# A change to a kernel

A Trainium2 kernel in Tile for eight cores. Each change is traced through the code before it is run; then its result is given, and at the end why.

## The reference

~~~python
import numpy as np
import jax
import jax.numpy as jnp
def _softmax(x, axis=-1):
    return jax.nn.softmax(x, axis=axis)
def _gelu(x):
    return jax.nn.gelu(x, approximate=True)
def _silu(x):
    return jax.nn.silu(x)
def _sigmoid(x):
    return jax.nn.sigmoid(x)
def _layernorm(x, axis=-1, eps=1e-05):
    m = jnp.mean(x, axis=axis, keepdims=True)
    v = jnp.var(x, axis=axis, keepdims=True)
    return (x - m) / jnp.sqrt(v + eps)
def _scatter_add(tgt, idx, src, axis=0):
    return tgt.at[idx].add(src)
def _segment_sum(src, seg, n):
    return jax.ops.segment_sum(src, seg, n)
kernel_name = 'mk_macaron_d1_jaxref_r4_5ff95c'
def setup_float32(seed: int=0):
    np.random.seed(seed)
    _w = jnp.asarray
    def _L0_attn_setup():
        import jax, jax.numpy as jnp
        import numpy as np
        CHUNK = 32
        key = jax.random.key(0)
        ks = jax.random.split(key, 7)
        B, T, D = (4, 2048, 256)
        s = 1.0 / np.sqrt(D)
        return {'x': jax.random.normal(ks[0], (B, T, D), jnp.float32), 'W_q': jax.random.normal(ks[1], (D, D), jnp.float32) * s, 'W_k': jax.random.normal(ks[2], (D, D), jnp.float32) * s, 'W_v': jax.random.normal(ks[3], (D, D), jnp.float32) * s, 'W_g': jax.random.normal(ks[4], (D, D), jnp.float32) * s, 'W_o': jax.random.normal(ks[5], (D, D), jnp.float32) * s, 'log_decay': jax.random.normal(ks[6], (D,), jnp.float32) * 0.1}
    _L0_attn_in = _L0_attn_setup()
    def _L0_ffn_setup():
        import jax, jax.numpy as jnp
        import numpy as np
        B, N, D = (4, 1024, 256)
        E, S, F = (16, 64, 512)
        DO = 256
        EPS = 1e-05
        def _layernorm(x, g, b):
            mu = jnp.mean(x, axis=-1, keepdims=True)
            var = jnp.mean(jnp.square(x - mu), axis=-1, keepdims=True)
            return (x - mu) * jax.lax.rsqrt(var + EPS) * g + b
        key = jax.random.key(0)
        ks = jax.random.split(key, 8)
        d = {'x': jax.random.normal(ks[0], (B, N, D), dtype=jnp.float32), 'norm_g': jnp.ones((D,), jnp.float32), 'norm_b': jnp.zeros((D,), jnp.float32), 'slot_g': jnp.ones((D,), jnp.float32), 'slot_b': jnp.zeros((D,), jnp.float32), 'scale': jnp.ones((1,), jnp.float32), 'slot_embeds': jax.random.normal(ks[1], (E, S, D), jnp.float32) / np.sqrt(D), 'Wg': jax.random.normal(ks[2], (E, D, F), jnp.float32) * np.sqrt(2.0 / (D + F)), 'bg': jnp.zeros((E, F), jnp.float32), 'Wu': jax.random.normal(ks[3], (E, D, F), jnp.float32) * np.sqrt(2.0 / (D + F)), 'bu': jnp.zeros((E, F), jnp.float32), 'Wd': jax.random.normal(ks[4], (E, F, DO), jnp.float32) * np.sqrt(2.0 / (F + DO)), 'bd': jnp.zeros((E, DO), jnp.float32)}
        return d
    _L0_ffn_in = _L0_ffn_setup()
    _d = {'L0_attn_x': _L0_attn_in['x'], 'L0_attn_W_q': _L0_attn_in['W_q'], 'L0_attn_W_k': _L0_attn_in['W_k'], 'L0_attn_W_v': _L0_attn_in['W_v'], 'L0_attn_W_g': _L0_attn_in['W_g'], 'L0_attn_W_o': _L0_attn_in['W_o'], 'L0_attn_log_decay': _L0_attn_in['log_decay'], 'L0_ffn_norm_g': _L0_ffn_in['norm_g'], 'L0_ffn_norm_b': _L0_ffn_in['norm_b'], 'L0_ffn_slot_g': _L0_ffn_in['slot_g'], 'L0_ffn_slot_b': _L0_ffn_in['slot_b'], 'L0_ffn_scale': _L0_ffn_in['scale'], 'L0_ffn_slot_embeds': _L0_ffn_in['slot_embeds'], 'L0_ffn_Wg': _L0_ffn_in['Wg'], 'L0_ffn_bg': _L0_ffn_in['bg'], 'L0_ffn_Wu': _L0_ffn_in['Wu'], 'L0_ffn_bu': _L0_ffn_in['bu'], 'L0_ffn_Wd': _L0_ffn_in['Wd'], 'L0_ffn_bd': _L0_ffn_in['bd']}
    _x0 = _d['L0_attn_x']
    _d['L0_attn_x'] = jax.random.normal(jax.random.fold_in(jax.random.key(0), 1), (4, 2048, 256), dtype=_x0.dtype)
    del _x0
    return _d
def reference_float32(L0_attn_x, L0_attn_W_q, L0_attn_W_k, L0_attn_W_v, L0_attn_W_g, L0_attn_W_o, L0_attn_log_decay, L0_ffn_norm_g, L0_ffn_norm_b, L0_ffn_slot_g, L0_ffn_slot_b, L0_ffn_scale, L0_ffn_slot_embeds, L0_ffn_Wg, L0_ffn_bg, L0_ffn_Wu, L0_ffn_bu, L0_ffn_Wd, L0_ffn_bd):
    def _L0_attn_ref(x, W_q, W_k, W_v, W_g, W_o, log_decay):
        import jax, jax.numpy as jnp
        import numpy as np
        CHUNK = 32
        B, T, D = x.shape
        C = CHUNK
        nc = T // C
        Q = x @ W_q.T
        K = x @ W_k.T
        V = x @ W_v.T
        decay = jax.lax.stop_gradient(jax.nn.sigmoid(log_decay[0]))
        pos = jnp.arange(C, dtype=x.dtype)
        diff = pos[:, None] - pos[None, :]
        mask = jnp.where(diff >= 0, decay ** diff, jnp.zeros((), x.dtype))
        Qc = Q.reshape(B, nc, C, D)
        Kc = K.reshape(B, nc, C, D)
        Vc = V.reshape(B, nc, C, D)
        S = jnp.einsum('bncd,bnkd->bnck', Qc, Kc) * mask
        O = jnp.einsum('bnck,bnkd->bncd', S, Vc).reshape(B, T, D)
        gate = jax.nn.sigmoid(x @ W_g.T)
        out = gate * O @ W_o.T + x
        return out
    def _L0_ffn_ref(x, norm_g, norm_b, slot_g, slot_b, scale, slot_embeds, Wg, bg, Wu, bu, Wd, bd):
        import jax, jax.numpy as jnp
        import numpy as np
        B, N, D = (4, 1024, 256)
        E, S, F = (16, 64, 512)
        DO = 256
        EPS = 1e-05
        def _layernorm(x, g, b):
            mu = jnp.mean(x, axis=-1, keepdims=True)
            var = jnp.mean(jnp.square(x - mu), axis=-1, keepdims=True)
            return (x - mu) * jax.lax.rsqrt(var + EPS) * g + b
        x = _layernorm(x, norm_g, norm_b)
        se = _layernorm(slot_embeds, slot_g, slot_b) * scale
        logits = jnp.einsum('bnd,esd->bnes', x, se)
        dispatch = jax.nn.softmax(logits, axis=1)
        combine = jax.nn.softmax(logits.reshape(x.shape[0], x.shape[1], -1), axis=-1)
        slots = jnp.einsum('bnd,bnes->besd', x, dispatch)
        gate = jax.nn.gelu(jnp.einsum('besd,edf->besf', slots, Wg) + bg[None, :, None, :], approximate=False)
        up = jnp.einsum('besd,edf->besf', slots, Wu) + bu[None, :, None, :]
        eout = jnp.einsum('besf,efo->beso', gate * up, Wd) + bd[None, :, None, :]
        eout = eout.reshape(eout.shape[0], -1, eout.shape[-1])
        return jnp.einsum('bns,bso->bno', combine, eout)
    x = L0_attn_x
    x = x + 0.5 * _L0_ffn_ref(_layernorm(x, axis=-1), L0_ffn_norm_g, L0_ffn_norm_b, L0_ffn_slot_g, L0_ffn_slot_b, L0_ffn_scale, L0_ffn_slot_embeds, L0_ffn_Wg, L0_ffn_bg, L0_ffn_Wu, L0_ffn_bu, L0_ffn_Wd, L0_ffn_bd)
    x = x + _L0_attn_ref(_layernorm(x, axis=-1), L0_attn_W_q, L0_attn_W_k, L0_attn_W_v, L0_attn_W_g, L0_attn_W_o, L0_attn_log_decay)
    x = x + 0.5 * _L0_ffn_ref(_layernorm(x, axis=-1), L0_ffn_norm_g, L0_ffn_norm_b, L0_ffn_slot_g, L0_ffn_slot_b, L0_ffn_scale, L0_ffn_slot_embeds, L0_ffn_Wg, L0_ffn_bg, L0_ffn_Wu, L0_ffn_bu, L0_ffn_Wd, L0_ffn_bd)
    return x
_drawn_inputs = setup_float32
def setup_float32(seed=0):
    import zlib
    import numpy as np
    out = dict(_drawn_inputs(seed))
    spreads = {'L0_ffn_norm_g': (1.0, 0.2),
     'L0_ffn_norm_b': (0.0, 0.1),
     'L0_ffn_slot_g': (1.0, 0.2),
     'L0_ffn_slot_b': (0.0, 0.1),
     'L0_ffn_bg': (0.0, 0.1),
     'L0_ffn_bu': (0.0, 0.1),
     'L0_ffn_bd': (0.0, 0.1)}
    factors = {}
    for name, (base, spread) in spreads.items():
        noise = np.random.default_rng([zlib.crc32(name.encode()), seed]).standard_normal(out[name].shape)
        drawn = base * np.exp(spread * noise) if base else spread * noise
        out[name] = jnp.asarray(drawn.astype(out[name].dtype))
    for name, factor in factors.items():
        out[name] = (out[name] * factor).astype(out[name].dtype)
    return out
def setup_inputs():
    return {k: jnp.asarray(v).astype(jnp.bfloat16) for k, v in setup_float32(0).items()}
def reference(**inputs):
    out = reference_float32(**{k: v.astype(jnp.float32) for k, v in inputs.items()})
    return jax.tree.map(lambda v: v.astype(jnp.bfloat16), out)
~~~

## The kernel

This version passes the check below. Parts that the changes do not touch are left out, as marked.

~~~python
import concourse.bass as bass
import numpy as np
from contextlib import contextmanager
import concourse.tile as tile
from concourse import mybir
from concourse.libnrt import get_dma_mask_from_physical, logical_to_physical_core_id
from concourse.libnrt import PhysicalAddress
ACT = mybir.ActivationFunctionType
OP = mybir.AluOpType
AX = mybir.AxisListType
F32 = mybir.dt.float32
BF = mybir.dt.bfloat16
ENG = mybir.EngineType
D = 256
NT = 8
EPS = 1e-5
HOP = 0.16
LOOK = 0.1
NCH = 8
def input_shard_spec():
    ab = ("core_a", "core_b")
    return {
        "L0_attn_x": (ab, "hbm", None),
        "L0_ffn_Wg": ("hbm", None, None),
        "L0_ffn_Wu": ("hbm", None, None),
        "L0_ffn_Wd": ("hbm", None, None),
        "L0_ffn_bg": ("hbm", None),
        "L0_ffn_bu": ("hbm", None),
        "L0_ffn_bd": ("hbm", None),
    }
def _peer(arm, rank):
    base = arm.logical - arm.logical % 8
    phys = logical_to_physical_core_id(base + rank, arm.node_id_4)
    pa = PhysicalAddress.from_phys(phys)
    mask = get_dma_mask_from_physical(arm.pa.phys, phys)
    return dict(pid=pa.pnc, routing_id=pa.rid, dma_engine_mask=mask)
class _Op:
    __slots__ = ("eng", "fn", "dur", "lat", "deps", "idx", "start", "end", "prio", "succ", "nb")
def _is_ap(v):
    return hasattr(v, "tensor") and hasattr(v, "ap") and hasattr(v, "offset")
# ... lines 41 to 49 left out
    idx = np.zeros(1, dtype=np.int64)
    for st, n in dims[1:]:
        idx = (idx[:, None] + st * np.arange(n)[None, :]).reshape(-1)
    idx = np.unique(idx + off) * sz // 2
    if sz == 4:
        idx = np.concatenate([idx, idx + 1])
    return ap.tensor.name, p0 // 32, (p0 + np_ - 1) // 32, idx
class _Eng:
    def __init__(self, rec, name, real):
        self._r, self._n, self._e = rec, name, real
    def __getattr__(self, m):
        real = getattr(self._e, m)
        def call(*a, **k):
            self._r.record(self._n, m, real, a, k)
        return call
class _Rec:
    def __init__(self, tc):
        nc = tc.nc
        self.tc = tc
        self.ops = []
        self.last = {}
        self._grp = None
        self.V = _Eng(self, "DVE", nc.vector)
        self.S = _Eng(self, "ACT", nc.scalar)
        self.P = _Eng(self, "POOL", nc.gpsimd)
        self.T = _Eng(self, "PE", nc.tensor)
        self.Y = _Eng(self, "SP", nc.sync)
    def _state(self, name):
        if name not in self.last:
            self.last[name] = ({}, {})
        return self.last[name]
# ... lines 81 to 84 left out
        name, q0, q1, idx = b
        wr, rd = self._state(name)
# ... lines 87 to 98 left out
    def op(self, eng, fn, reads=(), writes=(), dur=0.1, lat=0.0, nb=0):
        o = _Op()
        o.eng, o.fn, o.dur, o.lat, o.nb = eng, fn, dur, lat, nb
        o.deps, o.idx, o.succ = set(), len(self.ops), []
        self.ops.append(o)
        for r in reads:
            self._touch(o, r, False)
        for w in writes:
            self._touch(o, w, True)
        o.deps.discard(o.idx)
        return o
# ... lines 110 to 169 left out
    def group(self):
        self._grp = []
        yield
        g, self._grp = self._grp, None
        def go():
            for c in g:
                c[0]()
        self.op("PE", go, [r for c in g for r in c[1]], [w for c in g for w in c[2]],
                sum(c[3] for c in g), g[-1][4])
    @staticmethod
    def _hop(o, q):
        if o.nb:
            return 0.0
        if o.eng == q.eng:
            return 0.0 if o.eng == "PE" else 0.13
        return HOP + o.lat
    def schedule(self):
# ... lines 187 to 198 left out
        free = {}
        left = [len(o.deps) for o in ops]
        avail = {}
        ready = {}
        for o in ops:
            if not left[o.idx]:
                ready.setdefault(o.eng, []).append((0.0, o.idx))
        done = 0
        order = []
        dma = 0.0
        while done < len(ops):
            best = None
            for e, lst in ready.items():
                if not lst:
                    continue
                f = free.get(e, 0.0)
                t = max(f, min(r for r, _ in lst))
                if best is None or t < best[0]:
                    best = (t, e)
            t, e = best
            lst = ready[e]
            cand = [(-ops[i].prio, i, r) for r, i in lst if r <= t + LOOK]
            _, i, r = min(cand)
            t = max(t, r)
            lst.remove((r, i))
# ... lines 224 to 227 left out
            if o.nb:
                dma = max(dma, o.end + 0.7) + o.nb / 345e3
                fin = dma + (0.9 if e in ("SP", "ACT") else 0.1)
            order.append(i)
            done += 1
# ... lines 233 to 238 left out
        self.est = max(o.end for o in ops)
        return order
    def run(self):
        order = self.schedule()
        E = ENG
        with self.tc.manual_schedule(engines={E.PE, E.Activation, E.DVE, E.Pool, E.SP}):
            for i in order:
                self.ops[i].fn()
def kernel(tc, ins, outs):
    with tc.sbuf_pool(name="const", bufs=1) as cp, \
         tc.psum_pool(name="ps", bufs=1) as pp:
        _body(tc, ins, outs, cp, pp)
def _body(tc, ins, outs, cp, pp):
    nc = tc.nc
    ins = {k: v[:] for k, v in ins.items()}
    out = outs[0][:]
    slsend = [cp.tile([128, 4, 130], mybir.dt.int32, name="slsend")] * 2
    slrecv = [cp.tile([128, 4, 130], mybir.dt.int32, name=f"slrecv{k}") for k in range(2)]
    eown = [cp.tile([128, 4, 256], BF, name="eown")] * 2
    erecv = [cp.tile([128, 4, 256], BF, name=f"erecv{k}") for k in range(2)]
    orecv = cp.tile([128, NCH, 7, NT // NCH, 256], BF, name="orecv")
    osend = cp.tile([128, NT, D], BF, name="sb")
    wTh = [cp.tile([128, 516], mybir.dt.int32, name=f"wTh{k}") for k in range(2)]
    with tc.collective(
        replica_groups=[list(range(8))],
        shared_outs=[t[:] for t in slrecv + erecv] + [orecv[:], wTh[0][:]],
        sems=7 + NCH,
    ) as cc:
        R = _Rec(tc)
        _main(tc, nc, R, ins, out, cp, pp, cc, list(cc.sems),
              slsend, slrecv, eown, erecv, orecv, osend, wTh)
        R.run()
def _main(tc, nc, R, ins, out, cp, pp, cc, sems, slsend, slrecv, eown, erecv, orecv, osend, wTh):
    V, S, P, T, Y = R.V, R.S, R.P, R.T, R.Y
    rots = {}
    def rot(name, shape, dt, n):
        if name not in rots:
            rots[name] = [[cp.tile(shape, dt, name=f"{name}{k}") for k in range(n)], 0]
        r = rots[name]
        r[1] += 1
        return r[0][(r[1] - 1) % n]
    def const(name, shape, dt):
        return cp.tile(shape, dt, name=name)
    ps = pp.tile([128, 8, 512], F32, name="ps")
    def bank(b, lo=0, hi=512):
        return ps[:, b, lo:hi]
    def bank2(b):
        return ps[:, b:b + 2, :].rearrange("p b c -> p (b c)")
    def bankh(b, lo=0, hi=1024):
        return ps[:, b, :].bitcast(BF)[:, lo:hi]
    qn = {}
    def quarter(b):
        q = qn.get(b, 0)
        qn[b] = q + 1
        return bankh(b, (q % 4) * 256, (q % 4) * 256 + 256)
    def swap(dst, src, sem):
        box = {}
        def send():
            for arm in tc.SwitchCoreId([ENG.Pool], n=128):
                rank = arm.logical % 8
                to = _peer(arm, rank ^ 1)
                cc.remote_dma(dst, src, remote_sem=sem, **to)
                box["inc"] = bin(to["dma_engine_mask"]).count("1")
        def wait():
            cc.wait_inc(sem, box["inc"], acquire=[dst])
        s = R.op("POOL", send, [src], [], 0.5, 0.0, src.nbytes())
        w = R.op("POOL", wait, [src], [dst], 0.05)
        w.deps.add(s.idx)
        return s
    xb = const("xb", [128, NT, D], BF)
    xv = ins["L0_attn_x"].flatten_outer_dims().rearrange("(i p) d -> p i d", p=128)
    for lo, hi in ((0, 2), (2, 5), (5, 8)):
        Y.dma_start(xb[:, lo:hi, :], xv[:, lo:hi, :])
    rows = const("rows", [128, 4, D], BF)
    scl = const("scl", [128, 1], BF)
    S.dma_start(scl[:], ins["L0_ffn_scale"].unsqueeze(0).broadcast_to([128, 1]))
    for k, nm in ((0, "slot_g"), (2, "norm_g"), (3, "norm_b"), (1, "slot_b")):
        S.dma_start(rows[:, k, :], ins["L0_ffn_" + nm].unsqueeze(0).broadcast_to([128, D]))
    sb = osend
    sev = ins["L0_ffn_slot_embeds"].flatten_outer_dims()
    def load_se():
        pid = nc.sync.partition_id()
        own = nc.sync.snap((pid % 2) * 512)
        nc.sync.dma_start(sb[:, 0:4, :],
                          sev[bass.ds(own, 512), :].rearrange("(i p) d -> p i d", p=128))
    R.op("SP", load_se, [], [sb[:, 0:4]], 1.5, 0.0, 262144)
    ldt = const("ldt", [128, 1], BF)
    Y.dma_start(ldt[:], ins["L0_attn_log_decay"][0:1].unsqueeze(0).broadcast_to([128, 1]))
    gbr = const("gbr", [4, 128], BF)
    for q, nm in enumerate(["norm_g", "norm_b"]):
        Y.dma_start(gbr[2 * q:2 * q + 2, :], ins["L0_ffn_" + nm].rearrange("(k p) -> k p", p=128))
    bdt = const("bdt", [128, 4, D], BF)
    bdv = ins["L0_ffn_bd"].rearrange("(j e) d -> e j d", e=2)
    for e in range(2):
        Y.dma_start(bdt[64 * e:64 * e + 64], bdv[e:e + 1].broadcast_to([64, 4, D]))
    bgu = const("bgu", [128, 2, 4, 128], BF)
    P.memset(bgu[:], 0.0)
    wat = {}
    for nm in ["W_q", "W_k", "W_v", "W_g", "W_o"]:
        wat[nm] = const("n" + nm, [128, 2, D], BF)
        Y.dma_start(wat[nm][:], ins["L0_attn_" + nm].rearrange("(k p) d -> p k d", p=128))
    for q, nm in enumerate(["bg", "bu"]):
        Y.dma_start(bgu[0:8, q], ins["L0_ffn_" + nm].rearrange("(j e) (f p) -> (e f) j p", e=2, p=128))
    wg = const("wg", [128, 8, 2, 512], BF)
    wu = const("wu", [128, 8, 2, 512], BF)
    wd = const("wd", [128, 4, 4, 2, 256], BF)
    ident = const("ident", [128, 128], BF)
    def mk_ident():
        g = nc.gpsimd
        g.memset(ident[:], 1.0)
        g.affine_select(out=ident[:], in_=ident[:], compare_op=OP.is_equal, fill=0.0, base=0,
                        pattern=[[-1, 128]], channel_multiplier=1)
    R.op("POOL", mk_ident, [], [ident[:]], 0.5)
    mhalf = const("mhalf", [128, NT], F32)
    P.memset(mhalf[:], -0.5)
# ... lines 354 to 357 left out
    def mk_sel():
        g = nc.gpsimd
        g.memset(sel[:], 1.0)
        g.affine_select(out=sel[:], in_=sel[:], compare_op=OP.is_ge, fill=0.0, base=0,
                        pattern=[[1, 512]], channel_multiplier=-64)
        g.affine_select(out=sel[:], in_=sel[:], compare_op=OP.is_ge, fill=0.0, base=63,
                        pattern=[[-1, 512]], channel_multiplier=64)
    R.op("POOL", mk_sel, [], [sel[:]], 2.0)
    def stats(srcs, a, b):
        k = len(srcs)
        st = rot("bn", [128, 4, 6], F32, 8)
        mv = rot("mv", [128, 4, 2], F32, 8)
        r = rot("r", [128, 4], F32, 8)
        t = rot("rst", [128, 4], F32, 8)
        for q, s_ in enumerate(srcs):
            V.bn_stats(st[:, q, :], s_)
            V.bn_aggr(mv[:, q, :], st[:, q, :])
        P.tensor_scalar(t[:, 0:k], mv[:, 0:k, 1], a, b, op0=OP.mult, op1=OP.add)
        P.tensor_tensor(r[:, 0:k], t[:, 0:k], mhalf[:, 0:k], op=OP.pow)
        return mv, r
    sclf = const("sclf", [128, 1], F32)
    V.tensor_copy(sclf[:], scl[:])
    GN = const("GN", [128, D], F32)
    GB = const("GB", [128, D], F32)
    BN = const("BN", [128, 258], F32)
    tb = rot("lc", [128, 1024], BF, 2)[:, 0:512].bitcast(F32)
    sg = const("sg", [128, 4], F32)
    Dm = [const(f"Dm{k}", [128, NT, 512], BF) for k in range(2)]
    P.memset(BN[:, 128:129], 0.0)
    V.scalar_tensor_tensor(GN[:], in0=rows[:, 0, :], scalar=sclf[:], in1=rows[:, 2, :],
                           op0=OP.mult, op1=OP.mult)
    V.scalar_tensor_tensor(GB[:], in0=rows[:, 0, :], scalar=sclf[:], in1=rows[:, 3, :],
                           op0=OP.mult, op1=OP.mult)
    V.tensor_reduce(sg[:, 0:1], GB[:], axis=AX.X, op=OP.add)
    V.tensor_scalar(sg[:, 1:2], sg[:, 0:1], -1.0, None, op0=OP.mult)
    V.scalar_tensor_tensor(tb[:, 0:256], in0=rows[:, 1, :], scalar=sclf[:], in1=rows[:, 3, :],
                           op0=OP.mult, op1=OP.mult)
    V.tensor_reduce(sg[:, 2:3], tb[:, 0:256], axis=AX.X, op=OP.add)
    V.scalar_tensor_tensor(tb[:, 0:256], in0=rows[:, 1, :], scalar=sclf[:], in1=rows[:, 2, :],
                           op0=OP.mult, op1=OP.mult)
    V.tensor_scalar(BN[:, 0:128], tb[:, 0:128], tb[:, 255:256], None, op0=OP.subtract)
    V.tensor_scalar(BN[:, 129:257], tb[:, 128:256], tb[:, 255:256], None, op0=OP.subtract)
    wv = [w[:, 0:512].bitcast(BF).rearrange("p (k s) -> p k s", k=2) for w in wTh]
    cv = [w[:, 512:516].bitcast(F32) for w in wTh]
    wD = const("wD", [128, 2, 512], BF)
    jk = const("jk", [128, D], BF)
    def se_group(lo, n, mv, r):
        u = Dm[0][:, lo:lo + n, :].bitcast(F32)
        t = Dm[1][:].rearrange("p a b -> p (a b)")[:, lo * 516:(lo + n) * 516].bitcast(F32) \
            .rearrange("p (a b) -> p a b", b=258)
        sm = rot("sm", [128, 4, 4], F32, 2)
        for q in range(n):
            V.scalar_tensor_tensor(u[:, q, :], in0=sb[:, lo + q, :], scalar=mv[:, q, 0:1], in1=GN[:],
                                   op0=OP.subtract, op1=OP.mult)
        V.scalar_tensor_tensor(sm[:, 1, 0:n], in0=u[:, :, 255], scalar=-1.0, in1=r[:, 0:n],
                               op0=OP.mult, op1=OP.mult)
        for q in range(n):
            S.activation(t[:, q, :].rearrange("p (a b) -> p a b", b=129)[:, :, 0:128],
                         u[:, q, :].rearrange("p (a b) -> p a b", b=128), ACT.Identity,
                         scale=r[:, q:q + 1], bias=sm[:, 1, q:q + 1])
        for q in range(n):
            V.tensor_tensor_reduce(out=jk[:], in0=sb[:, lo + q, :], in1=GB[:], scale=1.0, scalar=0.0,
                                   op0=OP.mult, op1=OP.add, accum_out=sm[:, 0, q:q + 1])
        V.scalar_tensor_tensor(sm[:, 2, 0:n], in0=mv[:, 0:n, 0], scalar=sg[:, 1:2], in1=sm[:, 0, 0:n],
                               op0=OP.mult, op1=OP.add)
        V.tensor_tensor(sm[:, 3, 0:n], sm[:, 2, 0:n], r[:, 0:n], op=OP.mult)
        V.tensor_scalar(cv[1][:, lo:lo + n], sm[:, 3, 0:n], sg[:, 2:3], None, op0=OP.add)
        V.tensor_scalar(t[:, :, 128], sm[:, 3, 0:n], sg[:, 2:3], None, op0=OP.add)
        for q in range(n):
            i = lo + q
            wl = rot("wl", [128, D], BF, 2)
            P.tensor_tensor(wl[:], t[:, q, 0:256], BN[:, 0:256], op=OP.add)
            pt = quarter(7)
            for k in range(2):
                T.transpose(pt[:, k * 128:(k + 1) * 128], wl[:, k * 128:(k + 1) * 128], ident[:])
            S.copy(wv[1][:, :, i * 128:(i + 1) * 128], pt.rearrange("p (k s) -> p k s", k=2))
    x1 = const("x1", [128, NT, D], F32)
    xT = const("xT", [128, NT, 2, 128], BF)
    CT = const("CT", [128, NT, 8, 128], BF)
    negm = const("negm", [128, NT], F32)
    csum = const("csum", [128, NT], F32)
    crec = const("crec", [128, NT], F32)
    run = const("run", [128, 1024], BF)
    def ffn_in(i, src, mv, r, q, pt, lb, ct_copy):
        V.tensor_scalar(
            xh[:, i, :].rearrange("p (a b) -> p a b", b=129)[:, :, 0:128],
            src.rearrange("p (a b) -> p a b", b=128),
            mv[:, q, 0:1], r[:, q:q + 1], op0=OP.subtract, op1=OP.mult)
        for k in range(2):
            T.transpose(pt[:, k * 128:(k + 1) * 128], xh[:, i, k * 128:(k + 1) * 128], ident[:])
        S.copy(xT[:, i].rearrange("p k s -> p (k s)"), pt)
        L = bank2(lb)
        for h in range(2):
            with R.group():
                for k in range(2):
                    T.matmul(L[:, h * 512:(h + 1) * 512], lhsT=xT[:, i, k, :],
                             rhs=wv[h][:, k, :], start=(k == 0), stop=(k == 1))
        lc = run if i == 0 else rot("lc", [128, 1024], BF, 2)
        V.tensor_scalar(lc[:], L, -1.0, None, op0=OP.mult, op1=OP.min,
                        accum_out=negm[:, i:i + 1])
        C = rot("C", [128, 1024], BF, 3)
        S.activation(C[:], L, ACT.Exp, bias=negm[:, i:i + 1], accum_out=csum[:, i:i + 1])
        if i:
            V.tensor_tensor(run[:], run[:], lc[:], op=OP.min)
        dst = CT[:, i].rearrange("p t n -> p (t n)")
        for ct, lo, n, copies in ct_copy:
            for st in range(lo, lo + n):
                T.transpose(ct[:, (st - lo) * 128:(st - lo + 1) * 128],
                            C[:, st * 128:(st + 1) * 128], ident[:])
            for eng, a, b in copies:
                eng(dst[:, a:b], ct[:, a - lo * 128:b - lo * 128])
    dum = const("dum", [128, 2], F32)
    def ffn_mid(f):
        rr = rot("rr", [128, NT], F32, 2)
        rB = rot("rB", [128, NT], BF, 2)
        rS = rot("rS", [128, NT], F32, 2)
        for h in range(2):
            pt = bankh(4, h * 512, h * 512 + 512)
            hs = slice(4 * h, 4 * h + 4)
            for q in range(4):
                st = 4 * h + q
                T.transpose(pt[:, q * 128:(q + 1) * 128], run[:, st * 128:(st + 1) * 128], ident[:])
            V.tensor_reduce(rS[:, hs], pt.rearrange("p (t n) -> p t n", t=4), axis=AX.X, op=OP.min)
            V.tensor_tensor(rB[:, hs], rS[:, hs], cv[h], op=OP.add)
            for q in range(4):
                T.matmul(ps[0:1, 5, q * 128:(q + 1) * 128] if h == 0 else ps[0:1, 6, q * 128:(q + 1) * 128],
                         lhsT=rB[:, 4 * h + q:4 * h + q + 1], rhs=ident[:], start=True, stop=True)
            (V.tensor_copy if h == 0 else S.copy)(wD[0:1, h, :], ps[0:1, 5 + h, :])
        V.tensor_copy(rr[:], rB[:])
        nd = 0
        for h in range(2):
            for g in range(4):
                L = bank2((0, 2, 6)[nd % 3])
                nd += 1
                for q in range(2):
                    i = 2 * g + q
                    with R.group():
                        T.matmul(L[:, q * 512:(q + 1) * 512], lhsT=xT[:, i, 0, :],
                                 rhs=wv[h][:, 0, :], start=True, stop=False)
                        T.matmul(L[:, q * 512:(q + 1) * 512], lhsT=xT[:, i, 1, :],
                                 rhs=wD[:, h, :], start=False, stop=True)
                S.activation(Dm[h][:, 2 * g:2 * g + 2, :].rearrange("p q s -> p (q s)"), L, ACT.Exp)
            if h == 0:
                for j in range(4):
                    acc = bank(4 + j % 2)
                    with R.group():
                        for i in range(NT):
                            T.matmul(acc[:, 0:257], lhsT=Dm[0][:, i, j * 128:(j + 1) * 128],
                                     rhs=xh[:, i, 0:257], start=(i == 0), stop=(i == NT - 1))
                    V.tensor_copy(slsend[f][:, j, 0:128].bitcast(BF).rearrange("p (a b) -> p a b", b=128),
                                  acc[:, 0:258].rearrange("p (a b) -> p a b", b=129)[:, :, 0:128])
                    sc = slsend[f][:, j, 128:130].bitcast(F32)
                    V.tensor_copy(sc[:, 0:1], acc[:, 128:129])
                    V.tensor_copy(sc[:, 1:2], rr[:, j:j + 1])
                swap(slrecv[f][:], slsend[f][:], sems[f])
        rv = slrecv[f][:, :, 128:130].bitcast(F32)
        mn = rot("mn", [128, 4], F32, 2)
        V.tensor_tensor(mn[:], rr[:, 4:8], rv[:, :, 1], op=OP.min)
        ee = rot("ee", [128, 2, 4], F32, 2)
        V.tensor_tensor(ee[:, 0], mn[:], rr[:, 4:8], op=OP.subtract)
        V.tensor_tensor(ee[:, 1], mn[:], rv[:, :, 1], op=OP.subtract)
        S.activation(ee[:], ee[:], ACT.Exp)
        S.activation(dum[:, 0:1], ee[:, 0, 0:1], ACT.Gelu)
        R.ops[-1].dur = 1.4
        t1 = [(rot("C", [128, 1024], BF, 3) if j < 3 else rot("lc", [128, 1024], BF, 2))[:, 0:516].bitcast(F32)
              for j in range(4)]
        sl = [rot("sl", [128, D], BF, 4) for _ in range(4)]
        for j in range(4):
            S.activation(t1[j].rearrange("p (a b) -> p a b", b=129)[:, :, 0:128],
                         slrecv[f][:, j, 0:128].bitcast(BF).rearrange("p (a b) -> p a b", b=128),
                         ACT.Copy, scale=ee[:, 1, j:j + 1])
            V.tensor_tensor(t1[j][:, 128:129], ee[:, 1, j:j + 1], rv[:, j, 0:1], op=OP.mult)
        for j in range(4):
            acc = bank(4 + j)
            with R.group():
                for i in range(NT):
                    T.matmul(acc[:, 0:257], lhsT=Dm[1][:, i, j * 128:(j + 1) * 128],
                             rhs=xh[:, i, 0:257], start=(i == 0), stop=(i == NT - 1))
            v = t1[j]
            V.scalar_tensor_tensor(v[:, 0:257], in0=acc[:, 0:257], scalar=ee[:, 0, j:j + 1],
                                   in1=v[:, 0:257], op0=OP.mult, op1=OP.add)
            den = rot("den", [128, 1], F32, 4)
            V.reciprocal(den[:], v[:, 128:129])
            V.tensor_scalar(sl[j][:].rearrange("p (a b) -> p a b", b=128),
                            v.rearrange("p (a b) -> p a b", b=129)[:, :, 0:128],
                            den[:], None, op0=OP.mult)
        for j in range(4):
            pt = quarter(3)
            for k in range(2):
                T.transpose(pt[:, k * 128:(k + 1) * 128], sl[j][:, k * 128:(k + 1) * 128], ident[:])
            sT = rot("sT", [128, 2, 128], BF, 3)
            V.tensor_scalar(sT[:, 0, :], pt[:, 0:128], gbf[:, 0:1], gbf[:, 2:3],
                            op0=OP.mult, op1=OP.add)
            S.activation(sT[:, 1, :], pt[:, 128:256], ACT.Identity, scale=gbf[:, 1:2], bias=gbf[:, 3:4])
            b0 = 0 if j % 2 == 0 else 4
            for g, w_ in ((0, wg), (1, wu)):
                dst = bank(b0 + g)
                with R.group():
                    T.matmul(dst, lhsT=bgu[:, g, j, :], rhs=sel[:], start=True, stop=False)
                    for e in range(2):
                        for ft in range(4):
                            c0 = e * 256 + ft * 64
                            for k in range(2):
                                T.matmul(dst[:, c0:c0 + 64],
                                         lhsT=w_[:, 2 * j + e, k, ft * 128:(ft + 1) * 128],
                                         rhs=sT[:, k, e * 64:(e + 1) * 64],
                                         start=False, stop=(e == 1 and ft == 3 and k == 1))
            gl = rot("gl", [128, 512], BF, 2)
            S.activation(gl[:], bank(b0), ACT.Gelu)
            hh = rot("hh", [128, 4, 2, 64], BF, 2)
            V.tensor_tensor(hh[:].rearrange("p f e s -> p e f s"),
                            bank(b0 + 1).rearrange("p (e f s) -> p e f s", e=2, f=4),
                            gl[:].rearrange("p (e f s) -> p e f s", e=2, f=4), op=OP.mult)
            db = (2, 6, 2, 7)[j]
            with R.group():
                for ft in range(4):
                    for e in range(2):
                        T.matmul(ps[64 * e:64 * e + 64, db, 0:256], lhsT=hh[:, ft, e, :],
                                 rhs=wd[:, j, ft, e, :], start=(ft == 0), stop=(ft == 3),
                                 tile_position=(0, 64 * e))
            V.tensor_tensor(eown[f][:, j, :], bank(db, 0, 256), bdt[:, j, :], op=OP.add)
            if j == 2:
                swap(erecv[f][:, 0:3], eown[f][:, 0:3], sems[2 + f])
            if j == 3:
                swap(erecv[f][:, 3:4], eown[f][:, 3:4], sems[4 + f])
        S.activation(dum[:, 1:2], gl[:, 0:1], ACT.Tanh)
        R.ops[-1].dur = 1.4
        V.reciprocal(crec[:], csum[:])
        V.tensor_scalar(crec[:], crec[:], 0.5, None, op0=OP.mult)
    def combine(f, i, b, split):
        acc = bank(b, 0, 256)
        def part(sts):
            with R.group():
                for st in sts:
                    src = eown[f] if st >= 4 else erecv[f]
                    T.matmul(acc, lhsT=CT[:, i, st, :], rhs=src[:, st % 4, :],
                             start=(st == 4), stop=(st == 3))
        if split:
            part((4, 5, 6))
            part((7,))
            part((0, 1, 2))
            part((3,))
        else:
            part((4, 5, 6, 7, 0, 1, 2, 3))
        return acc
    for g in range(2):
        mv, r = stats([sb[:, 2 * g + q, :] for q in range(2)], 1.0, EPS)
        se_group(2 * g, 2, mv, r)
    xch = swap(wTh[0][:], wTh[1][:], sems[6])
    P.memset(wg[:, 0, 0, 0:1], 0.0)
    R.ops[-1].deps.add(xch.idx)
    wgv = ins["L0_ffn_Wg"].rearrange("e (k p) f -> p e k f", p=128)
    wuv = ins["L0_ffn_Wu"].rearrange("e (k p) f -> p e k f", p=128)
    first_w = len(R.ops)
    for e in range(8):
        Y.dma_start(wg[:, e], wgv[:, e])
        Y.dma_start(wu[:, e], wuv[:, e])
        Y.dma_start(wd[:, e // 2, :, e % 2, :],
                    ins["L0_ffn_Wd"][e].rearrange("(f p) o -> p f o", p=128))
    for n_, o in enumerate(R.ops[first_w:]):
        if n_:
            o.deps.add(first_w + n_ - 1)
    xs = []
    for g in range(4):
        xs.append(stats([xb[:, 2 * g + q, :] for q in range(2)], 1.0 + EPS, EPS * EPS))
    for h in range(2):
        P.tensor_copy(wD[:, h, :], wv[h][:, 1, :])
    for i in range(NT):
        mv, r = xs[i // 2]
        ffn_in(i, xb[:, i, :], mv, r, i % 2, quarter(4), 2 * (i % 2),
               [(bankh(5 + i % 2), 0, 8, [(S.copy, 0, 768), (V.tensor_copy, 768, 1024)])])
    gbf = const("gbf", [128, 4], F32)
    pt = quarter(7)
    T.transpose(pt[:, 0:4], gbr[:], ident[0:4, 0:4])
    V.tensor_copy(gbf[:], pt[:, 0:4])
    Am = const("Am", [128, 2, D], BF)
    for it in range(2):
        pa = bank(7, it * 256, it * 256 + 256)
        with R.group():
            for o in range(2):
                T.matmul(pa, lhsT=wat["W_q"][:, o, it * 128:(it + 1) * 128],
                         rhs=wat["W_k"][:, o, :], start=(o == 0), stop=(o == 1))
        S.copy(Am[:, it, :], pa)
    wTt = {}
    for n_, nm in enumerate(["W_v", "W_g", "W_o"]):
        wTt[nm] = const("t" + nm, [128, 2, D], BF)
        pt = bankh(7, (n_ % 2) * 512, (n_ % 2) * 512 + 512)
        for it in range(2):
            for o in range(2):
                T.transpose(pt[:, it * 256 + o * 128:it * 256 + (o + 1) * 128],
                            wat[nm][:, o, it * 128:(it + 1) * 128], ident[:])
        S.copy(wTt[nm][:].rearrange("p k d -> p (k d)"), pt)
    mask = const("mask", [128, 4, 32], F32)
    dif = const("dif", [128, 32], F32)
# ... lines 652 to 655 left out
    def mk_dif():
        for b in range(4):
            nc.gpsimd.iota(dif[32 * b:32 * b + 32, :], pattern=[[1, 32]], base=0,
                           channel_multiplier=-1, allow_small_or_imprecise_dtypes=True)
    R.op("POOL", mk_dif, [], [dif[:]], 0.6)
    S.activation(dec[:], ldt[:], ACT.Tanh, scale=0.5)
    V.tensor_scalar(dec[:], dec[:], 0.5, 0.5, op0=OP.mult, op1=OP.add)
    V.tensor_scalar(dps[:], dif[:], 0.0, None, op0=OP.max)
    V.tensor_scalar(dif[:], dif[:], 0.0, 0.5, op0=OP.is_ge, op1=OP.mult)
    P.tensor_tensor(pw[:], dec[:].broadcast_to([128, 32]), dps[:], op=OP.pow)
    R.ops[-1].deps.update(o.idx for o in R.ops[xch.idx:-1] if o.eng == "PE")
    P.tensor_tensor(pw[:], pw[:], dif[:], op=OP.mult)
    for b in range(4):
        P.tensor_copy(mask[32 * b:32 * b + 32, b, :], pw[32 * b:32 * b + 32, :])
    ffn_mid(0)
    def first(i, b, split):
        acc = combine(0, i, b, split)
        V.scalar_tensor_tensor(x1[:, i, :], in0=acc, scalar=crec[:, i:i + 1],
                               in1=xb[:, i, :], op0=OP.mult, op1=OP.add)
    def attn_tile(i):
        if i >= 5:
            first(i, 4, False)
        mv, r = stats([x1[:, i, :]], 1.0, EPS)
        y = rot("y", [128, D], BF, 3)
        V.tensor_scalar(y[:], x1[:, i, :], mv[:, 0, 0:1], r[:, 0:1],
                        op0=OP.subtract, op1=OP.mult)
        P.tensor_tensor(x1[:, i, :], x1[:, i, :], y[:], op=OP.add)
        pt = bankh(6, 512, 768)
        for k in range(2):
            T.transpose(pt[:, k * 128:(k + 1) * 128], y[:, k * 128:(k + 1) * 128], ident[:])
        yT = rot("yT", [128, 2, 128], BF, 3)
        S.copy(yT[:].rearrange("p k s -> p (k s)"), pt)
# ... lines 688 to 732 left out
    TPC = NT // NCH
    ov = out.flatten_outer_dims().rearrange("(r i p) d -> p r i d", r=8, i=NT, p=128)
    def gather(c):
        lo, hi = c * TPC, (c + 1) * TPC
        pl, ph = lo - LAG * TPC, hi - LAG * TPC
        def go():
            for arm in tc.SwitchCoreId([ENG.Pool, ENG.SP], n=128):
                rank = arm.logical % 8
                if rank == 0:
# ... lines 742 to 747 left out
                    if pl >= 0:
                        cc.wait_inc(sems[7 + c - LAG], tot, acquire=[orecv[:, c - LAG]])
                        for i in range(pl, ph):
                            nc.sync.dma_start(ov[:, 1:8, i], orecv[:, c - LAG, :, i - pl])
# ... lines 752 to 756 left out
    LAG = 2
# ... lines 758 to 766 left out
~~~

## The check

Each version is built for the chip and then run in the instruction-level simulator with its race detector on. The run must end, and the outputs must be finite and agree with the reference within bounds. A version can fail by a data race, a semaphore race, a deadlock, NaN or inf, wrong values, a read of memory that it has not written, or a refusal by the build. The simulator fills memory that was never written with NaN and refuses most reads of bytes that still belong to an earlier tile. Tile gives a tile its slot at its first write; tiles of one tag take their slots in the order in which the code first writes them, while other ready work may be reordered; a deadlock over slots is found when the kernel is built.

## Change 1, to the kernel above

~~~diff
--- before.py
+++ after.py
@@ -258,17 +258,17 @@
     erecv = [cp.tile([128, 4, 256], BF, name=f"erecv{k}") for k in range(2)]
     orecv = cp.tile([128, NCH, 7, NT // NCH, 256], BF, name="orecv")
     osend = cp.tile([128, NT, D], BF, name="sb")
-    wTh = [cp.tile([128, 516], mybir.dt.int32, name=f"wTh{k}") for k in range(2)]
+    wTa = cp.tile([128, 8, 129], mybir.dt.int32, name="wTa")
     with tc.collective(
         replica_groups=[list(range(8))],
-        shared_outs=[t[:] for t in slrecv + erecv] + [orecv[:], wTh[0][:]],
+        shared_outs=[t[:] for t in slrecv + erecv] + [orecv[:], wTa[:]],
         sems=7 + NCH,
     ) as cc:
         R = _Rec(tc)
         _main(tc, nc, R, ins, out, cp, pp, cc, list(cc.sems),
-              slsend, slrecv, eown, erecv, orecv, osend, wTh)
+              slsend, slrecv, eown, erecv, orecv, osend, wTa)
         R.run()
-def _main(tc, nc, R, ins, out, cp, pp, cc, sems, slsend, slrecv, eown, erecv, orecv, osend, wTh):
+def _main(tc, nc, R, ins, out, cp, pp, cc, sems, slsend, slrecv, eown, erecv, orecv, osend, wTa):
     V, S, P, T, Y = R.V, R.S, R.P, R.T, R.Y
     rots = {}
     def rot(name, shape, dt, n):
@@ -318,10 +318,9 @@
     sev = ins["L0_ffn_slot_embeds"].flatten_outer_dims()
     def load_se():
         pid = nc.sync.partition_id()
-        own = nc.sync.snap((pid % 2) * 512)
-        nc.sync.dma_start(sb[:, 0:4, :],
-                          sev[bass.ds(own, 512), :].rearrange("(i p) d -> p i d", p=128))
-    R.op("SP", load_se, [], [sb[:, 0:4]], 1.5, 0.0, 262144)
+        own = nc.sync.snap(pid * 128)
+        nc.sync.dma_start(sb[:, 0, :], sev[bass.ds(own, 128), :])
+    R.op("SP", load_se, [], [sb[:, 0]], 1.5, 0.0, 65536)
     ldt = const("ldt", [128, 1], BF)
     Y.dma_start(ldt[:], ins["L0_attn_log_decay"][0:1].unsqueeze(0).broadcast_to([128, 1]))
     gbr = const("gbr", [4, 128], BF)
@@ -397,40 +396,61 @@
                            op0=OP.mult, op1=OP.mult)
     V.tensor_scalar(BN[:, 0:128], tb[:, 0:128], tb[:, 255:256], None, op0=OP.subtract)
     V.tensor_scalar(BN[:, 129:257], tb[:, 128:256], tb[:, 255:256], None, op0=OP.subtract)
-    wv = [w[:, 0:512].bitcast(BF).rearrange("p (k s) -> p k s", k=2) for w in wTh]
-    cv = [w[:, 512:516].bitcast(F32) for w in wTh]
     wD = const("wD", [128, 2, 512], BF)
+    wm = const("wm", [128, 129], mybir.dt.int32)
     jk = const("jk", [128, D], BF)
-    def se_group(lo, n, mv, r):
-        u = Dm[0][:, lo:lo + n, :].bitcast(F32)
-        t = Dm[1][:].rearrange("p a b -> p (a b)")[:, lo * 516:(lo + n) * 516].bitcast(F32) \
-            .rearrange("p (a b) -> p a b", b=258)
-        sm = rot("sm", [128, 4, 4], F32, 2)
-        for q in range(n):
-            V.scalar_tensor_tensor(u[:, q, :], in0=sb[:, lo + q, :], scalar=mv[:, q, 0:1], in1=GN[:],
-                                   op0=OP.subtract, op1=OP.mult)
-        V.scalar_tensor_tensor(sm[:, 1, 0:n], in0=u[:, :, 255], scalar=-1.0, in1=r[:, 0:n],
+    def wr(h, k):
+        return wTa[:, 4 * h:4 * h + 4, k * 64:(k + 1) * 64].bitcast(BF)
+    def cv(h):
+        return wTa[:, 4 * h:4 * h + 4, 128:129].bitcast(F32)[:, :, 0]
+    def se_tile(mv, r):
+        se = sb[:, 0, :]
+        u = Dm[0][:, 0, :].bitcast(F32)
+        t = Dm[1][:].rearrange("p a b -> p (a b)")[:, 0:516].bitcast(F32)
+        sm = const("sm", [128, 4], F32)
+        V.scalar_tensor_tensor(u, in0=se, scalar=mv[:, 0, 0:1], in1=GN[:],
+                               op0=OP.subtract, op1=OP.mult)
+        V.scalar_tensor_tensor(sm[:, 1:2], in0=u[:, 255:256], scalar=-1.0, in1=r[:, 0:1],
                                op0=OP.mult, op1=OP.mult)
-        for q in range(n):
-            S.activation(t[:, q, :].rearrange("p (a b) -> p a b", b=129)[:, :, 0:128],
-                         u[:, q, :].rearrange("p (a b) -> p a b", b=128), ACT.Identity,
-                         scale=r[:, q:q + 1], bias=sm[:, 1, q:q + 1])
-        for q in range(n):
-            V.tensor_tensor_reduce(out=jk[:], in0=sb[:, lo + q, :], in1=GB[:], scale=1.0, scalar=0.0,
-                                   op0=OP.mult, op1=OP.add, accum_out=sm[:, 0, q:q + 1])
-        V.scalar_tensor_tensor(sm[:, 2, 0:n], in0=mv[:, 0:n, 0], scalar=sg[:, 1:2], in1=sm[:, 0, 0:n],
+        V.tensor_tensor_reduce(out=jk[:], in0=se, in1=GB[:], scale=1.0, scalar=0.0,
+                               op0=OP.mult, op1=OP.add, accum_out=sm[:, 0:1])
+        V.scalar_tensor_tensor(sm[:, 2:3], in0=mv[:, 0, 0:1], scalar=sg[:, 1:2], in1=sm[:, 0:1],
                                op0=OP.mult, op1=OP.add)
-        V.tensor_tensor(sm[:, 3, 0:n], sm[:, 2, 0:n], r[:, 0:n], op=OP.mult)
-        V.tensor_scalar(cv[1][:, lo:lo + n], sm[:, 3, 0:n], sg[:, 2:3], None, op0=OP.add)
-        V.tensor_scalar(t[:, :, 128], sm[:, 3, 0:n], sg[:, 2:3], None, op0=OP.add)
-        for q in range(n):
-            i = lo + q
-            wl = rot("wl", [128, D], BF, 2)
-            P.tensor_tensor(wl[:], t[:, q, 0:256], BN[:, 0:256], op=OP.add)
-            pt = quarter(7)
-            for k in range(2):
-                T.transpose(pt[:, k * 128:(k + 1) * 128], wl[:, k * 128:(k + 1) * 128], ident[:])
-            S.copy(wv[1][:, :, i * 128:(i + 1) * 128], pt.rearrange("p (k s) -> p k s", k=2))
+        V.tensor_scalar(t[:, 128:129], sm[:, 2:3], r[:, 0:1], sg[:, 2:3], op0=OP.mult, op1=OP.add)
+        V.tensor_copy(wm[:, 128:129].bitcast(F32), t[:, 128:129])
+        S.activation(t.rearrange("p (a b) -> p a b", b=129)[:, :, 0:128],
+                     u.rearrange("p (a b) -> p a b", b=128), ACT.Identity,
+                     scale=r[:, 0:1], bias=sm[:, 1:2])
+        wl = const("wl", [128, D], BF)
+        V.tensor_tensor(wl[:], t[:, 0:256], BN[:, 0:256], op=OP.add)
+        pt = quarter(7)
+        for k in range(2):
+            T.transpose(pt[:, k * 128:(k + 1) * 128], wl[:, k * 128:(k + 1) * 128], ident[:])
+        S.copy(wm[:, 0:128].bitcast(BF), pt)
+    def spread():
+        def place(t, rank):
+            return (4 if rank % 2 == t // 4 else 0) + t % 4
+        box = set()
+        def send():
+            for arm in tc.SwitchCoreId([ENG.Pool], n=128):
+                rank = arm.logical % 8
+                tot = 0
+                for x in (1, 2, 3, 4, 5, 6, 7):
+                    to = _peer(arm, rank ^ x)
+                    cc.remote_dma(wTa[:, place(rank, rank ^ x)], wm[:], remote_sem=sems[6], **to)
+                    src = logical_to_physical_core_id(arm.logical - rank + (rank ^ x), arm.node_id_4)
+                    tot += bin(get_dma_mask_from_physical(src, arm.pa.phys)).count("1")
+                box.add(tot)
+                me = place(rank, rank)
+                nc.gpsimd.tensor_copy(wTa[:, me, 0:128].bitcast(BF), wm[:, 0:128].bitcast(BF))
+                nc.gpsimd.tensor_copy(wTa[:, me, 128:129].bitcast(F32), wm[:, 128:129].bitcast(F32))
+            assert len(box) == 1, box
+        def wait():
+            cc.wait_inc(sems[6], min(box), acquire=[wTa[:]])
+        s_ = R.op("POOL", send, [wm[:]], [], 2.5, 0.0, 66048 * 7)
+        w = R.op("POOL", wait, [wm[:]], [wTa[:]], 0.5)
+        w.deps.add(s_.idx)
+        return s_
     x1 = const("x1", [128, NT, D], F32)
     xT = const("xT", [128, NT, 2, 128], BF)
     CT = const("CT", [128, NT, 8, 128], BF)
@@ -450,8 +470,8 @@
         for h in range(2):
             with R.group():
                 for k in range(2):
-                    T.matmul(L[:, h * 512:(h + 1) * 512], lhsT=xT[:, i, k, :],
-                             rhs=wv[h][:, k, :], start=(k == 0), stop=(k == 1))
+                    T.matmul(L[:, h * 512:(h + 1) * 512].rearrange("p (a b) -> p a b", b=128),
+                             lhsT=xT[:, i, k, :], rhs=wr(h, k), start=(k == 0), stop=(k == 1))
         lc = run if i == 0 else rot("lc", [128, 1024], BF, 2)
         V.tensor_scalar(lc[:], L, -1.0, None, op0=OP.mult, op1=OP.min,
                         accum_out=negm[:, i:i + 1])
@@ -478,7 +498,7 @@
                 st = 4 * h + q
                 T.transpose(pt[:, q * 128:(q + 1) * 128], run[:, st * 128:(st + 1) * 128], ident[:])
             V.tensor_reduce(rS[:, hs], pt.rearrange("p (t n) -> p t n", t=4), axis=AX.X, op=OP.min)
-            V.tensor_tensor(rB[:, hs], rS[:, hs], cv[h], op=OP.add)
+            V.tensor_tensor(rB[:, hs], rS[:, hs], cv(h), op=OP.add)
             for q in range(4):
                 T.matmul(ps[0:1, 5, q * 128:(q + 1) * 128] if h == 0 else ps[0:1, 6, q * 128:(q + 1) * 128],
                          lhsT=rB[:, 4 * h + q:4 * h + q + 1], rhs=ident[:], start=True, stop=True)
@@ -492,8 +512,8 @@
                 for q in range(2):
                     i = 2 * g + q
                     with R.group():
-                        T.matmul(L[:, q * 512:(q + 1) * 512], lhsT=xT[:, i, 0, :],
-                                 rhs=wv[h][:, 0, :], start=True, stop=False)
+                        T.matmul(L[:, q * 512:(q + 1) * 512].rearrange("p (a b) -> p a b", b=128),
+                                 lhsT=xT[:, i, 0, :], rhs=wr(h, 0), start=True, stop=False)
                         T.matmul(L[:, q * 512:(q + 1) * 512], lhsT=xT[:, i, 1, :],
                                  rhs=wD[:, h, :], start=False, stop=True)
                 S.activation(Dm[h][:, 2 * g:2 * g + 2, :].rearrange("p q s -> p (q s)"), L, ACT.Exp)
@@ -600,10 +620,8 @@
         else:
             part((4, 5, 6, 7, 0, 1, 2, 3))
         return acc
-    for g in range(2):
-        mv, r = stats([sb[:, 2 * g + q, :] for q in range(2)], 1.0, EPS)
-        se_group(2 * g, 2, mv, r)
-    xch = swap(wTh[0][:], wTh[1][:], sems[6])
+    se_tile(*stats([sb[:, 0, :]], 1.0, EPS))
+    xch = spread()
     P.memset(wg[:, 0, 0, 0:1], 0.0)
     R.ops[-1].deps.add(xch.idx)
     wgv = ins["L0_ffn_Wg"].rearrange("e (k p) f -> p e k f", p=128)
@@ -621,7 +639,7 @@
     for g in range(4):
         xs.append(stats([xb[:, 2 * g + q, :] for q in range(2)], 1.0 + EPS, EPS * EPS))
     for h in range(2):
-        P.tensor_copy(wD[:, h, :], wv[h][:, 1, :])
+        P.tensor_copy(wD[:, h, :].rearrange("p (a b) -> p a b", b=128), wr(h, 1))
     for i in range(NT):
         mv, r = xs[i // 2]
         ffn_in(i, xb[:, i, :], mv, r, i % 2, quarter(4), 2 * (i % 2),
~~~

### Trace

1. Hunks in order.
 - `_body`: two `wTh` tiles `[128,516]` int32 become one `wTa` `[128,8,129]` int32, and all of it is a shared output.
 - `load_se`: loads 128 rows at `pid * 128` into `sb[:, 0]` instead of 512 rows.
 - `se_group` becomes `se_tile` with new tiles `wm`, `sm` and `wl`. Its quarters of bank 7 drop from four to one.
 - `spread` replaces the swap on `sems[6]`. It makes seven remote sends, two local Pool copies and one wait.
 - `wr(h,k)` and `cv(h)` replace `wv` and `cv` in `ffn_in`, `ffn_mid` and the `wD` copy.
 - Call sites: one `stats`/`se_tile` pair, then `xch = spread()`.

2. Does each core still hold the right slots in each half? Before, `(pid % 2) * 512` made the own half tiles 0..3 on even cores and 4..7 on odd ones, stored as index 1. Now core r computes rows 128r..128r+127, which is tile r. `place(t, rank)` gives `4 + t%4` when `rank%2 == t//4`, else `t%4`.
 - Receiver 0: tiles 0..3 go to 4..7, and tiles 4..7 go to 0..3.
 - Receiver 5 (odd): tiles 4..7 go to 4..7, and tiles 0..3 go to 0..3.
 - Receiver 7: tile 7 goes to 7, and tile 3 goes to 3.
 
 For each receiver the map is one-to-one on 0..7. The sender uses `place(rank, rank ^ x)`, which is own tile and receiver rank. The local copy uses `place(rank, rank)`. Half 1 is still the own half, so the expert pairing in `slsend` and `eown` is kept. Closed by the `place` line.

3. Is the byte layout consistent? `pt` is 256 bf16: k=0 at 0..127 and k=1 at 128..255. `wm[:, 0:128].bitcast(BF)` is 256 bf16, so k starts at int32 column 64k. `wr` slices `k*64:(k+1)*64` of four tiles and bitcasts to `[128,4,128]` with a tile step of 258 bf16. The partition step is one row and the innermost run is contiguous. The matmul output is reshaped to `[128,4,128]`, 512 fp32 columns, which is one bank. In `ffn_mid` the second matmul of the group writes the same 512 columns flat, so accumulation meets the same elements. `cv` takes column 128 of four tiles as fp32, shape `[128,4]`, matching `rS[:, hs]`. Starts are at 516-byte multiples, which are aligned. Closed.

4. Is `se_tile` the same arithmetic? `u = (se - mean) * GN` is unchanged. `sm[:,1]` is -u255·r, as before. The constant was `(sm2 * r) + sg2` in two instructions and is now one `tensor_scalar` with two pointer scalars. Both are F32, which the Trainium skill's scalar-operand page requires to match. `t` is 516 bf16 of `Dm[1]`, 258 fp32. The activation fills 0..127 and 129..256, and column 128 comes from DVE. `wl` reads 0..255 and adds `BN[:, 0:256]`. `BN[:,128]` is memset 0 and its other columns are written before. Moving that add from Pool to DVE is legal: both inputs are in SBUF from partition 0. All of `wm` is written: 0..127 by `S.copy` and 128 by `V.tensor_copy`. Nothing unwritten is sent.

5. Are rows of `sb` read that are no longer loaded? The only reads in the changed part are `sb[:, 0, :]`, once in `stats` and again in `se_tile`. `load_se` declares a write of `sb[:, 0]`. `sb` is `osend`, whose later writes as output staging are in lines partly left out, with dependences by tile. Nothing printed reads rows 1..3 as slot embeds.

6. Is `bass.ds(own, 128)` in range? There are 1024 rows. With `pid` 0..7 the last start is 896 and the end 1024. The old form bounded the value by `% 2`; the new one leans on `partition_id()` being 0..7 and equal to `arm.logical % 8`. The replica group is `range(8)`, which supports this. What range the builder gives the register is not printed. A small risk of a refusal remains.

7. Does the wait count match the increments? Core r receives one DMA from each r^x, x=1..7, seven in all. `tot` adds the popcount of the mask from `src` to `arm.pa.phys`. The sender's mask is `get_dma_mask_from_physical(arm.pa.phys, phys)`, the same call with source first. So every increment is counted once. `sems[6]` has one wait, for the full sum, so no partial set can meet it, and no other use of it is printed. `gather` uses `sems[7 + ...]`. The assert requires equal sums over the arms. The XOR pattern gives each rank all seven others, and equality follows if popcounts go by relative position. The function is not printed, so this stays a second small risk.

8. Can the exchange hang? Every core issues seven sends before its wait, and `w.deps.add(s_.idx)` keeps that order. A send reads only the local `wm`. All eight cores are in the replica group, and `wTa[:]` is in `shared_outs`, so readiness covers each pair. No cycle is visible.

9. Is the local write into a shared output a race? The Pool copies write slot `me`, while peers write the other seven slots, disjoint by step 2. No reader of `wTa` comes before the wait: `wr` and `cv` readers are recorded after `wait`, which declares `[wTa[:]]` as written. The `send` op declares no write, but readers depend on `wait` and `wait` on `send`, so the emitted order is right. The semaphores for the real Pool copies come from Tile's tracking of the emitted instructions, which sees `wTa` written in the arm. Could the wait be taken as covering an unfinished copy? Issue order alone is not completion. The two touch the same tile and are tracked as write after write. How `acquire` orders a preceding local engine write is not shown. This is the riskiest access.

10. Is Pool reading across its cores a problem? The copies read `wm`, written by ACT and DVE, and write the same partitions. The later `P.tensor_copy(wD...)` reads `wTa` in the same partitions, each Q7 core its own 16. No core reads another's partitions.

11. PSUM bank 7: `quarter(7)` is now used once before `gbr`, so the `gbr` transpose uses bf16 columns 256..511 instead of 0..255. `Am` it=0 covers fp32 0..255, which is bf16 0..511, and its matmul comes after the `V.tensor_copy` of `gbf` by tile tracking. Both `Am` groups start with `start=True` and close before another begins, so bit clearing harms nothing.

12. Do names and space hold? `wTa` is 4128 bytes, equal to the old pair. `wm` adds 516, while `wl` and `sm` lose a copy each. No growth. `xch.idx` still names the send op, so the weight-load gate and the `deps.update` slice work.

13. Are the sends complete before weights overwrite anything? `wg` does not alias `wm`. `Dm` scratch is overwritten only in `ffn_mid`, after `wl` read it.

14. Weighing: no certain fault was found. Layout, placement and count all agree. What remains is possible only: the local Pool write into `wTa` ahead of the acquire; the unmodded `pid * 128`; and the assert. A pass is the forecast.

Verdict before the run: it passes the check (chance of passing: 73 in 100).

### Result

The version passed the check.

## Why change 1 passed

A near version produced NaN or inf:

~~~text
concourse.bass_interp.WorkerFailure: Worker process crashed during simulation: 3 (exit code 1)
Worker 3 raised bass_rust.NonfiniteError: wm_142 has 2 nan elements, 0.006056201550387597%
~~~

From that version to this one:

~~~diff
--- before.py
+++ after.py
@@ -259,5 +259,5 @@
     orecv = cp.tile([128, NCH, 7, NT // NCH, 256], BF, name="orecv")
     osend = cp.tile([128, NT, D], BF, name="sb")
-    wTa = cp.tile([128, 8, 258], BF, name="wTa")
+    wTa = cp.tile([128, 8, 129], mybir.dt.int32, name="wTa")
     with tc.collective(
         replica_groups=[list(range(8))],
@@ -398,10 +398,10 @@
     V.tensor_scalar(BN[:, 129:257], tb[:, 128:256], tb[:, 255:256], None, op0=OP.subtract)
     wD = const("wD", [128, 2, 512], BF)
-    wm = const("wm", [128, 258], BF)
+    wm = const("wm", [128, 129], mybir.dt.int32)
     jk = const("jk", [128, D], BF)
     def wr(h, k):
-        return wTa[:, 4 * h:4 * h + 4, k * 128:(k + 1) * 128]
+        return wTa[:, 4 * h:4 * h + 4, k * 64:(k + 1) * 64].bitcast(BF)
     def cv(h):
-        return wTa[:, 4 * h:4 * h + 4, 256:258].bitcast(F32)[:, :, 0]
+        return wTa[:, 4 * h:4 * h + 4, 128:129].bitcast(F32)[:, :, 0]
     def se_tile(mv, r):
         se = sb[:, 0, :]
@@ -418,5 +418,5 @@
                                op0=OP.mult, op1=OP.add)
         V.tensor_scalar(t[:, 128:129], sm[:, 2:3], r[:, 0:1], sg[:, 2:3], op0=OP.mult, op1=OP.add)
-        V.tensor_copy(wm[:, 256:258].bitcast(F32), t[:, 128:129])
+        V.tensor_copy(wm[:, 128:129].bitcast(F32), t[:, 128:129])
         S.activation(t.rearrange("p (a b) -> p a b", b=129)[:, :, 0:128],
                      u.rearrange("p (a b) -> p a b", b=128), ACT.Identity,
@@ -427,5 +427,5 @@
         for k in range(2):
             T.transpose(pt[:, k * 128:(k + 1) * 128], wl[:, k * 128:(k + 1) * 128], ident[:])
-        S.copy(wm[:, 0:256], pt)
+        S.copy(wm[:, 0:128].bitcast(BF), pt)
     def spread():
         def place(t, rank):
@@ -442,5 +442,7 @@
                     tot += bin(get_dma_mask_from_physical(src, arm.pa.phys)).count("1")
                 box.add(tot)
-                nc.gpsimd.tensor_copy(wTa[:, place(rank, rank)], wm[:])
+                me = place(rank, rank)
+                nc.gpsimd.tensor_copy(wTa[:, me, 0:128].bitcast(BF), wm[:, 0:128].bitcast(BF))
+                nc.gpsimd.tensor_copy(wTa[:, me, 128:129].bitcast(F32), wm[:, 128:129].bitcast(F32))
             assert len(box) == 1, box
         def wait():
~~~

The likeliest place to break is the packing of two dtypes in one 516-byte row: 256 bf16 weights and one fp32 constant. The near version declared `wm` as `[128, 258]` bf16 and wrote the constant through `wm[:, 256:258].bitcast(F32)`. Read back as bf16, the low half of a finite fp32 value is an arbitrary pattern, and some such patterns are NaN. The message counts 2 NaN elements in `wm_142`; 2 / (128 × 258) = 0.006056%, so the tile was scanned as bf16. The message does not name the reader. Likely it is `nc.gpsimd.tensor_copy(wTa[:, place(rank, rank)], wm[:])` or the `remote_dma` of `wm[:]`, both bf16 reads of the constant.

The passing version makes `wm` and `wTa` int32, where no pattern is NaN, so the raw sends are clean. It also splits the local copy: `wm[:, 0:128].bitcast(BF)` and `wm[:, 128:129].bitcast(F32)` each read values at the dtype in which they were written. `wr` and `cv` take the same split on the receiving side. The rule comes from the message and the code: bytes are read at the dtype that wrote them, or as integers. Whether the near version's bf16 copy would keep NaN bits on the chip is not run.

Placement holds separately: `place` maps the eight tiles one-to-one for each receiver, and `tot` sums the senders' masks.

The trace in hindsight. The forecast was right, but steps 3, 4 and 10 checked layout and initialisation, never the dtype at which `wm` is read, the point the near run turns on. Steps 2 and 7 closed placement and count.

Step 3, "Starts are at 516-byte multiples": `wr(h, 1)` starts 256 bytes further and `cv` 512 further; all remain multiples of 4.
Step 8, "seven sends before its wait": `cc.wait_inc` here only declares the count and holds no engine; later accesses of `wTa` wait.
Step 12, "lose a copy each": `wl` drops 512 bytes, but `sm` goes from 128 bytes to 16. With `wm` at 516, the net is 108 less.

Steps 6, 7 and 9 rested on unseen behaviour: the range of `pid`, equal totals and `acquire`. The pass settles them for the build and the simulator.

To carry over. When a change packs fp32 values beside bf16 data in one tile that is copied or sent whole, check the dtype of every read: each part at its written dtype, or the whole as integers.
